# A change to a kernel

A Trainium2 kernel in raw Bass. Each change is traced through the code before it is run; then its result is given, and at the end why.

## The inputs

From the reference program:

~~~python
kernel_name = 'mk_early_fusion_d1_tok_img1024_r4_4831ce'
~~~

The reference program's inputs, by name, type and shape:

~~~text
x: float32 [16, 3, 96, 96]
txt: float32 [16, 32, 256]
L0_tok_cls_token: float32 [1, 1, 256]
L0_tok_cls_pos_embedding: float32 [1, 1, 256]
L0_tok_ln1_g: float32 [768]
L0_tok_ln1_b: float32 [768]
L0_tok_W: float32 [768, 256]
L0_tok_bias: float32 [256]
L0_tok_ln2_g: float32 [256]
L0_tok_ln2_b: float32 [256]
L0_attn_wq: float32 [256, 256]
L0_attn_wk: float32 [256, 256]
L0_attn_wv: float32 [256, 256]
L0_ffn_shared_up: float32 [1, 256, 1024]
L0_ffn_shared_down: float32 [1, 1024, 256]
L0_ffn_routed_up: float32 [8, 256, 1024]
L0_ffn_routed_down: float32 [8, 1024, 256]
L0_ffn_router_w: float32 [256, 8]
~~~

## The kernel

This version passes the check below. Parts that the changes do not touch are left out, as marked.

~~~python
from contextlib import ExitStack
import concourse.bass as bass
from concourse import mybir
F32 = mybir.dt.float32
F32R = mybir.dt.float32r
I32 = mybir.dt.int32
U32 = mybir.dt.uint32
ALU = mybir.AluOpType
ACT = mybir.ActivationFunctionType
AX = mybir.AxisListType
P = 128
NB, NPATCH, NTXT, D, F, NE = 16, 36, 32, 256, 1024, 8
# ... lines 13 to 15 left out
EPS = 1e-5
KD = D // P
KF = F // P
TOK, NTOK = 96, 6
SHORT = NB * NPATCH % P
TROWS = [SHORT] + [P] * (NB * NPATCH // P)
NPT = len(TROWS)
FIRST = [sum(TROWS[:i]) for i in range(NPT)]
AROWS = [SHORT + 1] + TROWS[1:]
KP = PATCH // P
GB = 4
NG = NB // GB
GT = GB * SEQ
QSCALE = 1.0 / 16.0
NT = -(-T // P)
TPAD = NT * P
ROWS = [min(P, T - P * i) for i in range(NT)]
LAG = 3
SG = 3
NSG = NT // SG
SN = SG * P
# ... lines 37 to 43 stand in the diff
GROUPS_OF = [-(-min(SN * (q + 1), T) // GT) for q in range(NSG)]
FREE_ROWS = 13
EMPTY_AT = 4
S_VALID, S_RANK, S_THR, S_TILE = 0, NT, NT + NE, NT + NE + CAP
S_TOK = S_TILE + TILES
S_SPARE = S_TOK + NT
S_ONE = S_SPARE + 1
NSMALL = S_ONE + NE
def fusion_layer(nc, patches, txt, cls_token, cls_pos, ln1_gb, tok_w, tok_bias, ln2_g, ln2_b,
                 wq, wk, wv, w_up, w_dn, router_w, c_mats, c_small, c_pe, c_rope, out):
    ctx = ExitStack()
    early = ExitStack()
    shared = ExitStack()
    def sb(name, shape, dt=F32, where=ctx, side="left"):
        return where.enter_context(nc.sbuf_tensor(name, shape, dt, side=side))
    def sem(name):
        return ctx.enter_context(nc.semaphore(name))
    xn_d = nc.dram_tensor("normalized_tokens", [T + P, D], F32).ap()
    base_d = nc.dram_tensor("residual_tokens", [T, D], F32).ap()
    with ctx:
        mats = sb("mats", [P, 3, P])
# ... lines 65 to 68 left out
        stage = sb("stage", [P, 2, UPW])
# ... lines 70 to 74 left out
        eplace = sb("eplace", [1, TILES], I32)
        ekeep = sb("ekeep", [1, 2, TILES])
        ytab = sb("ytab", [1, 2, TILES])
        additions = sb("additions", [1, TILES], I32)
        tend_int = sb("tend_int", [1, NE], I32)
        rw = sb("rw", [P, KD, NE])
        rws = sb("rws", [P, 2, KD, NE], F32R)
        st2 = sb("st2", [SEQ, NG, GB, 6])
        mv2 = sb("mv2", [SEQ, NG, GB, 2])
        rs2 = sb("rs2", [SEQ, NG, GB])
        nb2 = sb("nb2", [SEQ, NG, GB])
        sp2 = sb("sp2", [SEQ, NG, GB])
        token = sb("token", [P, NT])
        slot = sb("slot", [P, 2 * NT])
        lane = sb("lane", [P, 2 * NT])
        mark = sb("mark", [P, 2 * NT])
        turn_count = sb("turn_count", [P, 2 * NT])
        lanes = sb("lanes", [P, P])
        tile_from = sb("tile_from", [P, TILES])
        gate = sb("gate", [P, TILES])
        dest = sb("dest", [P, TILES], I32)
# ... lines 96 to 101 stand in the diff
        before_y = ExitStack()
        hn2 = sb("hn2", [SEQ, 2, GB, D], where=before_y)
        rout = sb("rout", [P, 8, NT * NE], where=before_y)
        rpick = sb("rpick", [P, 2, NT * NE], where=before_y)
        rsel = sb("rsel", [P, (NT + 1) * NE], where=before_y)
        rcmp = sb("rcmp", [P, NE * CAP], where=before_y)
        zero = sb("zero", [P, D], where=before_y)
        sb("gap2", [P, 152], where=before_y)
        base = sb("base", [P, NT, D], where=before_y)
        before_y.close()
        xy_all = sb("xy_all", [P, TILES, D])
        ring0 = early.enter_context(nc.sbuf_tensor("ring0", [P, 2 * EW], F32))
        n = KP * D
        tw = ring0[:, 0:n].rearrange("p (k d) -> p k d", k=KP)
        pe = ring0[:, n:n + NPT * D].rearrange("p (i d) -> p i d", i=NPT)
        n += NPT * D
        wqk = ring0[:, n:n + 2 * KD * D].rearrange("p (w k d) -> p w k d", w=2, k=KD)
        n += 2 * KD * D
        wvs = ring0[:, n:n + KD * D].rearrange("p (k d) -> p k d", k=KD)
        slots12 = ExitStack()
        xp = sb("xp", [P, NPT, PATCH], where=slots12)
# ... lines 123 to 136 left out
        tn = sb("tn", [P, NPT, D], where=slots12)
        xtxt = sb("xtxt", [P, NG, D], where=slots12)
        h = sb("h", [SEQ, NB, D], where=slots12)
        vv = sb("vv", [SEQ, 2, GB, D], where=slots12)
        slots12.close()
        sb("slots12", [P, 4 * EW], where=early)
        turned = ExitStack()
        lturn = sb("lturn", [NE, TPAD], where=turned)
        turned.close()
        in_lane = sb("in_lane", [P, 2 * NT, P], where=early)
        above = sb("above", [P, 2 * NT, TILES], where=early)
        in_tile = sb("in_tile", [P, 2 * NT, TILES], where=early)
        told = sb("told", [P, 2 * NT, 2, TILES], where=early)
        tok = ExitStack()
        xT = sb("xT", [P, 2, KP, P], where=tok)
        tt = sb("tt", [P, NPT, D], where=tok)
        vecs = sb("vecs", [P, 2, D], where=tok)
        biasr = sb("biasr", [1, D], where=tok)
        tst = sb("tst", [P, 2 * NPT, 12], where=tok)
        tmv = sb("tmv", [P, 2 * NPT, 2], where=tok)
# ... lines 157 to 163 stand in the diff
        shared.close()
        hgT = sb("hgT", [P, 2, 2, KF, P], F32R, side="right")
        ps = ctx.enter_context(nc.psum_tensor("ps", [P, 8, 512], F32))
        patches_in = [sem(f"patches_in{i}") for i in range(NPT)]
        tok_w_in, tok_vec_in, consts_in = sem("tok_w_in"), sem("tok_vec_in"), sem("consts_in")
        attn_w_in, cls_in, router_in = sem("attn_w_in"), sem("cls_in"), sem("router_in")
        s_dve = sem("dve_chain")
        s_pool = sem("pool_chain")
        half_ready = sem("half_ready")
        t_stats, t_rstd, t_shift = sem("t_stats"), sem("t_rstd"), sem("t_shift")
        t_normed, t_tr, t_aff, t_gain = sem("t_normed"), sem("t_tr"), sem("t_aff"), sem("t_gain")
        t_mm, t_stats2, t_rstd2, t_done = sem("t_mm"), sem("t_stats2"), sem("t_rstd2"), sem("t_done")
        bias_in, pe_ready, ones_ready = sem("bias_in"), sem("pe_ready"), sem("ones_ready")
        first_in = sem("first_in")
        pe_in, rope_in, text_in = [sem(f"pe_in{i}") for i in range(NPT)], sem("rope_in"), sem("text_in")
        rows_of_text_in = sem("rows_of_text_in")
        x_stats, x_rstd, x_normed = sem("text_stats"), sem("text_rstd"), sem("text_normed")
        img_in = [sem(f"img_in{i}") for i in range(NPT)]
        a_stats, a_rstd, a_normed, a_tr, a_hT = (sem(n) for n in ("a_stats", "a_rstd", "a_normed", "a_tr", "a_hT"))
        a_norm_in, a_low, a_whi, a_w = sem("a_norm_in"), sem("a_low"), sem("a_whi"), sem("a_w")
        a_qk, a_rope, a_v, a_vs = (sem(n) for n in ("a_qk", "a_rope", "a_v", "a_vs"))
        a_scores, a_sub, a_exp, a_pT, a_pTs = (sem(n) for n in ("a_scores", "a_sub", "a_exp", "a_pT", "a_pTs"))
        a_pv, a_h2 = sem("a_pv"), sem("a_h2")
        f_shift = sem("f_shift")
        f_stats, f_rstd, f_normed, f_base, f_tr, f_hi, f_lo = (
            sem(n) for n in ("f_stats", "f_rstd", "f_normed", "f_base", "f_tr", "f_hi", "f_lo"))
        pads, rws_ready, logits = sem("pads"), sem("rws_ready"), sem("logits")
        l_turned, l_taken = sem("l_turned"), sem("l_taken")
        r_sub, r_exp, r_mask, r_prefix, r_tiles = (
            sem(n) for n in ("r_sub", "r_exp", "r_mask", "r_prefix", "r_tiles"))
        r_told, r_table_mm, r_table = sem("r_told"), sem("r_table_mm"), sem("r_table")
        xn_out = [sem(f"xn_out{i}") for i in range(2)]
        base_kept, base_in = sem("base_kept"), [sem(f"base_in{q}") for q in range(NSG)]
        trash_in = sem("trash_in")
        rows_in = [sem(f"rows_in{i}") for i in range(4)]
        p_high = sem("p_high")
        slot_free = sem("slot_free")
        empty_row = sem("empty_row")
        w_in = [sem(f"w_in{i}") for i in range(2)]
        w_free, w_ready = sem("w_free"), sem("w_ready")
        s_up, s_act, s_lo, s_down, s_base = (sem(n) for n in ("s_up", "s_act", "s_lo", "s_down", "s_base"))
        x_in = [sem(f"x_in{i}") for i in range(2)]
        x_tr, x_hi, x_lo = sem("x_tr"), sem("x_hi"), sem("x_lo")
        e_up, e_act, e_tr, e_hi, e_lo = (sem(n) for n in ("e_up", "e_act", "e_tr", "e_hi", "e_lo"))
        ffn_done, y_ready, y_out = sem("ffn_done"), sem("y_ready"), sem("y_out")
        r_additions = sem("r_additions")
        base_out, rows_free = sem("base_out"), sem("rows_free")
        def parts_of(i):
            p, parts = FIRST[i], []
            while p < FIRST[i] + TROWS[i]:
                n = min(NPATCH - p % NPATCH, FIRST[i] + TROWS[i] - p)
                parts.append((p // NPATCH, p % NPATCH, p - FIRST[i], n))
                p += n
            return parts
        def runs_of(i):
            runs = []
            for b, first, row, n in parts_of(i):
                if runs and n == NPATCH and runs[-1][4] == NPATCH:
                    runs[-1][1] += 1
                else:
                    runs.append([b, 1, first, row, n])
            return runs
        LAST_TILE = [max(i for i in range(NPT) if FIRST[i] < GB * NPATCH * (g + 1)) for g in range(NG)]
# ... lines 227 to 245 left out
        LANES, TABLE, TABLE_AT = 128, 256, 15
# ... lines 247 to 259 left out
        def _(sp):
# ... lines 261 to 301 left out
            def load_base(q):
                i0, i1 = SG * q, min(SG * (q + 1), T // P)
# ... lines 304 to 323 left out
            sp.dma_start(base[0:ROWS[NT - 1], NT - 1, :], base_d[P * (NT - 1):T, :]).then_inc(base_in[NSG - 1], 16)
            def store_base(q):
                i0, i1 = SG * q, min(SG * (q + 1), T // P)
                sp.wait_ge(s_base, SG * (q + 1))
                sp.dma_start(out[P * i0:P * i1, :].rearrange("(i p) d -> p i d", p=P), base[:, i0:i1, :]).then_inc(base_out, 16)
            def place_rows(t):
                sp.wait_ge(rows_in[t % 4], 16 * (t // 4 + 1))
                if t >= 2:
                    sp.wait_ge(x_tr, t - 1)
                sp.dma_start(xg[:, t % 2, :], xy_all[:, t, :]).then_inc(x_in[t % 2], 16)
            store_base(0)
            place_rows(0)
            place_rows(1)
            store_base(1)
            store_base(2)
            sp.dma_start(out[P * (NT - 1):T, :], base[0:ROWS[NT - 1], NT - 1, :]).then_inc(base_out, 16)
            for t in range(2, TILES):
                place_rows(t)
            sp.wait_ge(y_out, 16 * TILES)
        @block.gpsimd
        def _(pool):
            link_count = [0]
            def link(ins):
                link_count[0] += 1
                ins.then_inc(s_pool, 1)
                pool.wait_ge(s_pool, link_count[0])
            def load_weights(n):
                if n < 2 * NX:
                    if n >= 2:
                        pool.wait_ge(w_free, n - 1)
                    pool.dma_start(stage[:, n % 2, :], (w_up, w_dn)[n % 2][n // 2, :, :]).then_inc(w_in[n % 2], 16)
            def tiles_before(x):
                return pool.value_load(tend_int[0:1, x - 1:x], min_val=0, max_val=TILES)
            def split(x, part, c0, c1):
                pool.wait_ge(w_in[part], 16 * (x + 1))
                hi, lo = (ring[:, x % RING, v, UPW * part + c0:UPW * part + c1] for v in range(2))
                link(nc.gpsimd.tensor_scalar(hi, stage[:, part, c0:c1], 1.0, 0.0, ALU.mult, ALU.add))
                return nc.gpsimd.tensor_tensor(lo, stage[:, part, c0:c1], hi.bitcast(F32), ALU.subtract)
            def turn_done(x):
                pool.wait_ge(w_free, 2 * x + 2)
                pool.sem_inc(w_ready, 4)
            def prepare_half(x, part, c0=0, c1=UPW):
# ... lines 366 to 372 stand in the diff
                    return
                last.then_inc(w_free, 1)
                if part == 1:
                    turn_done(x)
                load_weights(2 * x + part + 2)
            link(nc.gpsimd.memset(half_neg[:, :], -0.5))
            pool.sem_inc(half_ready, 1)
            pool.dma_start(tt[SHORT:SHORT + 1, 0, :], cls_token).then_inc(cls_in, 16)
            pool.dma_start(pe[SHORT:SHORT + 1, 0, :], cls_pos).then_inc(cls_in, 16)
            nc.gpsimd.memset(trs[:, :], 1.0).then_inc(ones_ready, 1)
            nc.gpsimd.memset(hT_n[:, :, :, T:TPAD].bitcast(F32), 0.0).then_inc(pads, 1)
            def root(o, i, n, done):
                nc.gpsimd.tensor_tensor(o, i, half_neg[0:n, 0:o.shape[-1]], ALU.pow).then_inc(done, 1)
            def attention_root(i):
                pool.wait_ge(a_stats, i + 1)
                r = AROWS[i]
                root(ars[0:r, i:i + 1], amv[0:r, i, 1:2], r, a_rstd)
            def text_norm():
                pool.wait_ge(x_stats, 1)
                root(xrs[:, :], xmv[:, :, 1], P, x_rstd)
                pool.wait_ge(x_rstd, 1)
                for j in range(NG):
                    nc.gpsimd.tensor_scalar(xtxt[:, j, :], xtxt[:, j, :], xmv[:, j, 0:1], xrs[:, j:j + 1], ALU.subtract,
# ... lines 396 to 417 left out
            PIECE = UPW // 4
            def piece(x, n):
                part, k = n // 4, n % 4
                last = split(x, part, PIECE * k, PIECE * (k + 1))
                if k == 3:
                    last.then_inc(w_free, 1)
                    if part == 1:
                        turn_done(x)
                    load_weights(2 * x + part + 2)
# ... lines 427 to 436 left out
            load_weights(0)
# ... lines 438 to 444 left out
            load_weights(1)
# ... lines 446 to 467 left out
            piece(1, 0)
            piece(1, 1)
            flat_root(2)
            piece(1, 2)
            piece(1, 3)
            flat_root(3)
            for n in range(4, 8):
                piece(1, n)
            def gather_rows(t0, t1):
                for t in range(t0, t1):
                    if t >= 4:
                        pool.wait_ge(rows_in[t % 4], 16 * (t // 4))
                    pool.indirect_dma_start(
                        xy_all[:, t, :], None, xn_d,
                        bass.IndirectOffsetOnAxis(ap=dest[:, t:t + 1].bitcast(U32), axis=0)).then_inc(rows_in[t % 4], 16)
            def add_rows(t0, t1):
                for t in range(t0, t1):
                    if t >= 1:
                        pool.wait_ge(y_out, pool.value_load(additions[0:1, t:t + 1], min_val=16, max_val=16 * TILES))
                        pool.sem_inc(rows_free, 1)
# ... lines 488 to 505 stand in the diff
            prepare_half(4, 0)
            gather_rows(15, 17)
            prepare_half(4, 1)
            gather_rows(17, 19)
            add_rows(0, 1)
            prepare_half(5, 0)
            gather_rows(19, 21)
            add_rows(1, 2)
            prepare_half(5, 1)
            gather_rows(21, 23)
            add_rows(2, 3)
            prepare_half(6, 0)
            gather_rows(23, 25)
            prepare_half(6, 1)
            add_rows(3, 4)
            prepare_half(7, 0)
            add_rows(4, 5)
            prepare_half(7, 1)
            add_rows(5, 6)
            prepare_half(8, 0, 0, UPW // 2)
            add_rows(6, 8)
            prepare_half(8, 0, UPW // 2, UPW)
            add_rows(8, 10)
            prepare_half(8, 1, 0, UPW // 2)
            add_rows(10, 11)
            prepare_half(8, 1, UPW // 2, UPW)
            add_rows(11, TILES)
        @block.scalar
        def _(act):
# ... lines 535 to 558 left out
            def attention_copy(k):
                act.wait_ge(a_tr, k + 1)
                for o, i in placings(k, 0):
                    last = nc.scalar.activation(o, i, ACT.Copy)
                last.then_inc(a_hT, 1)
            def attention_values(g):
# ... lines 565 to 567 left out
                nc.scalar.activation(vv[:, g % 2, :, :].rearrange("p (a b) d -> p a (b d)", a=2),
                                     ps[0:SEQ, 6:8, :], ACT.Copy).then_inc(a_vs, 1)
# ... lines 570 to 577 left out
            def attention_probs(g):
# ... lines 579 to 581 left out
                nc.scalar.activation(prT[:, :, :], ps[0:SEQ, 6, 0:GT].rearrange("p (b s) -> p b s", b=GB),
                                     ACT.Copy).then_inc(a_pTs, 1)
# ... lines 584 to 592 left out
            def flat_base(g):
                for b in range(GB):
                    last = nc.scalar.activation(h[:, GB * g + b, :], h[:, GB * g + b, :], ACT.Identity,
                                                bias=nb2[:, g, b:b + 1], scale=sp2[:, g, b:b + 1])
                last.then_inc(f_base, 1)
            def flat_high(g):
                act.wait_ge(f_tr, g + 1)
                for c in range(KD):
                    nc.scalar.activation(hT_n[:, 0, c, GT * g:GT * (g + 1)], flat_ps(g, c), ACT.Copy).then_inc(f_hi, 1)
# ... lines 602 to 624 left out
            attention_norm(4)
            attention_values(0)
            attention_copy(8)
            for g in range(NG):
                attention_exp(g)
                attention_probs(g)
                if g >= 1:
                    flat_norm(g - 1)
                if g + 1 < NG:
                    attention_values(g + 1)
                if 1 <= g < NG - 1:
                    flat_high(g - 1)
                    flat_base(g - 1)
            def shared_act(n0, n1):
                for n in range(n0, n1):
                    act.wait_ge(s_up, n + 1)
                    up = ps[:, up_bank[n % 2], 0:SN]
                    if n >= HB:
                        act.wait_ge(s_down, n - HB + 1)
                    nc.scalar.activation(hid[:, n % HB, 0, :], up, ACT.Gelu)
                    nc.scalar.activation(up, up, ACT.Gelu).then_inc(s_act, 1)
# ... lines 646 to 659 stand in the diff
            flat_base(2)
            shared_act(3, 4)
            flat_norm(3)
            shared_act(4, 5)
            logits_copy(0)
            flat_high(3)
# ... lines 666 to 680 stand in the diff
                    act.wait_ge(e_up, 2 * s + 2)
                nc.scalar.activation(xgT[:, c, 0, :, :], ps[:, 4, 0:KD * P].rearrange("p (k t) -> p k t", k=KD),
                                     ACT.Copy).then_inc(x_hi, 1)
            for s in (-2, -1):
                x_high(s, s % 2, first=True)
            def step(s, c, first=False, x=True, up=True, tr=True):
                if x:
                    x_high(s, c, first)
                if up:
                    if not (first and s < 1):
                        act.wait_ge(e_tr, 2 * s)
                    for half in range(2):
                        act.wait_ge(e_up, 2 * s + (3 + half))
                        nc.scalar.activation(hg[:, 1 - c, 512 * half:512 * (half + 1)], ps[:, hidden_bank + half, :],
                                             ACT.Gelu).then_inc(e_act, 1)
                if tr:
                    if not (first and s < 2):
                        act.wait_ge(ffn_done, s)
                    for half in range(2):
                        act.wait_ge(e_tr, 2 * s + (1 + half))
                        nc.scalar.activation(hgT[:, c, 0, 4 * half:4 * half + 4, :],
                                             ps[:, turned_bank + half, :].rearrange("p (k t) -> p k t", k=4),
                                             ACT.Copy).then_inc(e_hi, 1)
            run_steps(act, step)
        @block.tensor
        def _(te):
            def transpose(o, i, n):
                return nc.tensor.transpose(o, i, ident[0:n, 0:n])
            def ring_place(turn):
                return nc.s_assert_within(turn % 4, 0, RING - 1,
                                          skip_runtime_bounds_check_because="eplace is made of a place in the ring")
# ... lines 712 to 794 left out
            def flat_transposes(g):
# ... lines 796 to 799 left out
                elif g == 3:
# ... lines 801 to 819 left out
            def router(q):
# ... lines 821 to 825 left out
                split_product(ps[0:NE, 7, 0:SN],
                              [([rws[:, v, c, :] for v in range(2)],
                                [hT_n[:, v, c, SN * q:SN * (q + 1)] for v in range(2)])
                               for c in range(KD)]).then_inc(l_turned, 1)
            def router_turn():
                te.wait_ge(l_taken, NSG)
                for i in range(NT):
                    last = transpose(ps[:, 7, SN + NE * i:SN + NE * (i + 1)], lturn[:, P * i:P * (i + 1)], NE)
                last.then_inc(logits, 1)
            def shared_up(n0, n1):
                for n in range(n0, n1):
                    q, f = n // KF, n % KF
# ... lines 838 to 840 left out
                    split_product(ps[:, up_bank[n % 2], 0:SN],
                                  [([ring[:, 0, v, F * c + P * f:F * c + P * (f + 1)] for v in range(2)],
                                    [hT_n[:, v, c, SN * q:SN * (q + 1)] for v in range(2)]) for c in range(KD)]
                                  ).then_inc(s_up, 1)
            def shared_down(n0, n1):
                for n in range(n0, n1):
                    q, f = n // KF, n % KF
# ... lines 848 to 851 left out
                    elif f == 0:
                        te.wait_ge(s_base, SG * q)
                    for j in range(SG):
                        a = [hid[:, n % HB, v, P * j:P * (j + 1)] for v in range(2)]
                        b = [ring[:, 0, v, UPW + D * f:UPW + D * (f + 1)] for v in range(2)]
                        for m, (x, y) in enumerate(((0, 0), (0, 1), (1, 0))):
                            last = nc.tensor.matmul(ps[:, down_bank[j], 0:D], a[x], b[y], start=f == 0 and m == 0,
                                                    stop=f == KF - 1 and m == 2)
# ... lines 860 to 895 left out
            te.wait_ge(w_ready, 4)
# ... lines 897 to 919 left out
            shared_steps(10, TABLE_AT)
# ... lines 921 to 926 left out
            last.then_inc(r_table_mm, 1)
            shared_steps(TABLE_AT, NSG * KF)
            te.wait_ge(r_tiles, 1)
            first_turn = te.value_load(eplace[0:1, 0:1], min_val=4, max_val=4 * NX + RING)
            for n in range(NSG * KF - LAG, NSG * KF):
                shared_down(n, n + 1)
                if n + 1 < NSG * KF:
                    x_transposes(n + 1 - NSG * KF, (n + 1 - NSG * KF) % 2, first=True)
            te.wait_ge(s_down, NSG * KF)
            te.sem_inc(ffn_done, 1)
            def step(s, c, first=False, x=True, up=True, tr=True):
                if x:
                    x_transposes(s, c, first)
                if up:
# ... lines 941 to 943 left out
                    else:
                        turn = te.value_load(eplace[0:1, bass.ds(s + 1, 1)], min_val=4, max_val=4 * NX + RING)
                    te.wait_ge(w_ready, turn + 1)
                    place = ring_place(turn)
                    w = ring[:, bass.ds(place, 1), :, :].rearrange("p a v n -> p (a v) n")
# ... lines 949 to 966 left out
                if not (first and s < 1):
# ... lines 968 to 970 left out
                    turn = te.value_load(eplace[0:1, bass.ds(s - 1, 1)], min_val=4, max_val=4 * NX + RING)
                    place = ring_place(turn)
                    w = ring[:, bass.ds(place, 1), :, :].rearrange("p a v n -> p (a v) n")
                    split_product(ps[:, 5, 0:D],
                                  [([hgT[:, 1 - c, v, k, :] for v in range(2)],
                                    [w[:, v, UPW + D * k:UPW + D * (k + 1)] for v in range(2)])
                                   for k in range(KF)]).then_inc(ffn_done, 1)
            run_steps(te, step)
        @block.vector
        def _(dve):
# ... lines 981 to 999 left out
            def tok_stats2(i):
# ... lines 1001 to 1008 left out
                v.scalar_tensor_tensor(out=tt[0:r, i, :], in0=o, scalar=tmv[0:r, n, 0:1], in1=vecs[0:r, 0, :],
                                       op0=ALU.subtract, op1=ALU.mult).then_inc(t_gain, 1)
# ... lines 1011 to 1040 left out
            def attention_low(k):
                dve.wait_ge(a_hT, k + 1)
                for (o, i), (high, _) in zip(placings(k, 1), placings(k, 0)):
                    last = v.tensor_tensor(o, i, high.bitcast(F32), ALU.subtract)
                last.then_inc(a_low, 1)
            def attention_weights():
                dve.wait_ge(a_whi, 1)
                v.tensor_tensor(wqk2[:, 1, :, :, :], wqk[:, :, :, :], wqk2[:, 0, :, :, :].bitcast(F32), ALU.subtract)
                v.tensor_tensor(wv2[:, 1, :, :], wvs[:, :, :], wv2[:, 0, :, :].bitcast(F32),
                                ALU.subtract).then_inc(a_w, 1)
# ... lines 1051 to 1059 left out
            def attention_rope(g):
                v.tensor_tensor(qk[:, 0, :, :], qk[:, 0, :, :], ps[:, 4:6, 0:GT], ALU.add)
                v.tensor_tensor(qk[:, 1, :, :], qk[:, 1, :, :], ps[:, 2:4, 0:GT], ALU.subtract).then_inc(a_rope, 1)
# ... lines 1063 to 1095 left out
            def flat_low(g):
                cols = slice(GT * g, GT * (g + 1))
                for c in range(KD):
                    dve.wait_ge(f_hi, KD * g + c + 1)
                    last = v.tensor_tensor(hT_n[:, 1, c, cols], flat_ps(g, c), hT_n[:, 0, c, cols].bitcast(F32), ALU.subtract)
# ... lines 1101 to 1150 left out
            v.tensor_tensor(rws[:, 1, :, :], rw[:, :, :], rws[:, 0, :, :].bitcast(F32), ALU.subtract).then_inc(rws_ready, 1)
            def shared_parts(n0, n1):
                for n in range(n0, n1):
                    dve.wait_ge(s_act, n + 1)
                    v.tensor_tensor(hid[:, n % HB, 1, :], ps[:, up_bank[n % 2], 0:SN], hid[:, n % HB, 0, :].bitcast(F32),
                                    ALU.subtract).then_inc(s_lo, 1)
            def shared_end(i0, i1):
                for i in range(i0, i1):
                    dve.wait_ge(s_down, KF * (i // SG + 1))
                    dve.wait_ge(base_in[i // SG], 16 * (1 + i // SG // (NSG - 1)))
                    r = ROWS[i]
                    v.tensor_tensor(base[0:r, i, :], base[0:r, i, :], ps[0:r, down_bank[i % SG], 0:D], ALU.add).then_inc(s_base, 1)
            for g in range(NG):
                attention_softmax(g)
                if g >= 1:
                    flat_stats(g - 1)
                attention_sums(g)
                if g + 1 < NG:
                    attention_turn(g + 1)
                if g >= 1:
                    flat_shift(g - 1)
                if g + 1 < NG:
                    attention_rope(g + 1)
                if g == NG - 1:
                    shared_parts(0, 1)
                attention_end(g)
                if 1 <= g < NG - 1:
                    flat_low(g - 1)
            flat_stats(3)
            shared_parts(1, 2)
            flat_low(2)
            shared_parts(2, 3)
            flat_shift(3)
# ... lines 1184 to 1189 stand in the diff
            dve.wait_ge(logits, 1)
            lg = n3(ps[:, 7, SN:SN + NT * NE])
            link(v.tensor_reduce(rsm[:, 0, :], lg, AX.X, ALU.max))
            v.tensor_tensor(n3(rout[:, 0, :]), lg, over_e(rsm[:, 0, :]), ALU.subtract).then_inc(r_sub, 1)
            dve.wait_ge(r_exp, 1)
            link(v.tensor_reduce(rsm[:, 1, :], n3(rout[:, 1, :]), AX.X, ALU.add))
            link(v.reciprocal(rsm[:, 2, :], rsm[:, 1, :]))
            link(v.tensor_tensor(n3(rout[:, 2, :]), n3(rout[:, 1, :]), over_e(rsm[:, 2, :]), ALU.mult))
            shared_parts(6, 7)
            for k in range(2):
                pk, gk = rout[:, 2 + k, :], rsm[:, 3 + k, :]
                pick = rpick[:, k, :]
                link(v.tensor_reduce(gk, n3(pk), AX.X, ALU.max))
                link(v.tensor_tensor(n3(rout[:, 4, :]), n3(pk), over_e(gk), ALU.is_equal))
                link(v.tensor_tensor(n3(rout[:, 4, :]), n3(rout[:, 4, :]), rank, ALU.mult))
                link(v.tensor_reduce(rsm[:, 5 + k, :], n3(rout[:, 4, :]), AX.X, ALU.max))
                link(v.tensor_tensor(n3(pick), over_e(rsm[:, 5 + k, :]), rank, ALU.is_equal))
                if k == 0:
                    link(v.scalar_tensor_tensor(out=rout[:, 3, :], in0=pick, scalar=-2.0, in1=pk,
                                                op0=ALU.mult, op1=ALU.add))
                    shared_parts(7, 8)
            link(v.tensor_tensor(rsel[:, 0:NE * NT], rpick[:, 0, :], rpick[:, 1, :], ALU.add))
            v.memset(rsel[:, NE * NT:], 0.0)
            v.tensor_tensor(n3(rsel[:, 0:NE * NT]), n3(rsel[:, 0:NE * NT]),
                            over_e(small[:, S_VALID:S_VALID + NT]), ALU.mult).then_inc(r_mask, 1)
# ... lines 1215 to 1220 stand in the diff
            c3 = rcmp[:, :].rearrange("p (e k) -> p e k", k=CAP)
            link(v.tensor_tensor(c3, rtab[:, 0, :].unsqueeze(2).to_broadcast([P, NE, CAP]),
                                 small[:, S_THR:S_THR + CAP].unsqueeze(1).to_broadcast([P, NE, CAP]), ALU.is_gt))
            link(v.tensor_reduce(rtab[:, 1, :], c3, AX.X, ALU.add))
            link(v.tensor_tensor_scan(rtab[:, 2, :], small[:, S_ONE:S_ONE + NE], rtab[:, 1, :], 0.0, ALU.mult, ALU.add))
            link(v.tensor_scalar(unused[:, :], rtab[:, 2, NE - 1:NE], -1.0, float(TILES), ALU.mult, ALU.add))
            link(v.tensor_scalar(rtab[:, 2, EMPTY_AT:], rtab[:, 2, EMPTY_AT:], unused[:, :], None, ALU.add))
            link(v.tensor_tensor(rtab[:, 3, :], rtab[:, 2, :], rtab[:, 1, :], ALU.subtract))
            link(v.tensor_scalar(rtab[:, 3, :], rtab[:, 3, :], float(P), None, ALU.mult))
# ... lines 1230 to 1235 stand in the diff
            link(last)
            link(v.tensor_copy(tend_int[:, :], rtab[0:1, 2, :]))
            TO = 2 * NT
            link(v.tensor_tensor(above[:, :, :], slot[:, :].unsqueeze(2).to_broadcast([P, TO, TILES]),
                                 tile_from[:, :].unsqueeze(1).to_broadcast([P, TO, TILES]), ALU.is_ge))
            link(v.tensor_reduce(turn_count[:, :], above[:, :, :], AX.X, ALU.add))
# ... lines 1242 to 1247 stand in the diff
                                 token[:, :].unsqueeze(1).to_broadcast([P, 2, NT]),
                                 lane[:, :].rearrange("p (k n) -> p k n", k=2), ALU.subtract))
            v.tensor_tensor(told[:, :, 0, :], in_tile[:, :, :], mark[:, :].unsqueeze(2).to_broadcast([P, TO, TILES]), ALU.mult)
# ... lines 1251 to 1259 stand in the diff
            link(v.tensor_reduce(etab[:, :], e3, AX.X, ALU.add))
            link(v.tensor_scalar(etab[:, :], etab[:, :], float(NE - 1), None, ALU.min))
            link(v.tensor_scalar(ekeep[:, 0, :], etab[0:1, :], float(RING - 1), float(-RING), ALU.is_ge, ALU.mult))
            link(v.tensor_scalar(ekeep[:, 1, :], etab[0:1, :], float(2 * RING - 1), float(-RING), ALU.is_ge, ALU.mult))
            link(v.tensor_tensor(ekeep[:, 0, :], ekeep[:, 0, :], ekeep[:, 1, :], ALU.add))
            link(v.tensor_scalar(ekeep[:, 1, :], etab[0:1, :], 5.0, 5.0, ALU.mult, ALU.add))
            v.tensor_tensor(eplace[:, :], ekeep[:, 0, :], ekeep[:, 1, :], ALU.add).then_inc(r_tiles, 1)
            tile_no = small[0:1, S_TILE:S_TILE + TILES]
            link(v.tensor_tensor(e3[0:1], e3[0:1], rtab[0:1, 2, :].unsqueeze(1).to_broadcast([1, TILES, NE]), ALU.mult))
            link(v.tensor_reduce(ytab[:, 0, :], e3[0:1], AX.X, ALU.max))
            first = rtab[0:1, 2, EMPTY_AT - 1:EMPTY_AT]
            link(v.tensor_tensor(unused[0:1, :], unused[0:1, :], first, ALU.add))
            link(v.tensor_scalar(ytab[:, 1, :], tile_no, unused[0:1, :], None, ALU.min))
            link(v.scalar_tensor_tensor(out=ytab[:, 1, :], in0=tile_no, scalar=first, in1=ytab[:, 1, :],
                                        op0=ALU.is_ge, op1=ALU.mult))
            link(v.tensor_tensor(ytab[:, 0, :], ytab[:, 0, :], ytab[:, 1, :], ALU.max))
            v.tensor_scalar(additions[:, :], ytab[:, 0, :], 1.0, 16.0, ALU.max, ALU.mult).then_inc(r_additions, 1)
            dve.wait_ge(r_table_mm, 1)
# ... lines 1278 to 1308 stand in the diff
                if tr:
                    for half in range(2):
                        dve.wait_ge(e_hi, 2 * s + (1 + half))
                        v.tensor_tensor(hgT[:, c, 1, 4 * half:4 * half + 4, :],
                                        ps[:, turned_bank + half, :].rearrange("p (k t) -> p k t", k=4),
                                        hgT[:, c, 0, 4 * half:4 * half + 4, :].bitcast(F32),
                                        ALU.subtract).then_inc(e_lo, 1)
                if not (first and s < 1):
                    dve.wait_ge(ffn_done, s + 1)
                    v.tensor_scalar(xy_all[:, bass.ds(s - 1, 1), :].rearrange("p a d -> p (a d)"), ps[:, 5, 0:D],
                                    gate[:, bass.ds(s - 1, 1)], None, ALU.mult).then_inc(y_ready, 1)
            run_steps(dve, step)
def kernel(**inputs):
    import numpy as np
    import concourse.bacc as bacc
    from concourse.bass_utils import run_bass_kernel_spmd
    a = {k.removeprefix("L0_"): np.asarray(v) for k, v in inputs.items()}
    f32 = np.float32
    side, ps = 6, 16
    patches = a["x"].reshape(NB, 3, side, ps, side, ps).transpose(0, 2, 4, 3, 5, 1).reshape(NB * NPATCH, PATCH)
# ... lines 1329 to 1346 left out
    arrays = {
# ... lines 1348 to 1351 left out
        "w_up": up.reshape(NX, KD, P, F).transpose(0, 2, 1, 3).reshape(NX, P, UPW),
        "w_dn": down.reshape(NX, KF, P, D).transpose(0, 2, 1, 3).reshape(NX, P, UPW),
# ... lines 1354 to 1364 left out
~~~

## The check

Each version is built for the chip and then run in the instruction-level simulator with its race detector on. The run must end, and the outputs must be finite and agree with the reference within bounds. A version can fail by a data race, a semaphore race, a deadlock, NaN or inf, wrong values, a read of memory that it has not written, or a refusal by the build. The simulator fills memory that was never written with NaN and refuses most reads of bytes that still belong to an earlier tile. The race detector takes semaphore waits and drains, with what follows from them, as order. Queue order serves between TensorE's matmuls and transposes, except in the row-tile case below; on another engine it does not order a compute instruction's write after an earlier compute instruction's read, whatever the distance. It also counts as data races, when nothing orders them, two engines on one PSUM bank and 32-partition quadrant, reads included; two matmuls from different row tiles of one tiling mode into one bank and quadrant; and two Pool instructions in which different Q7 cores both read or both write the same 16 partitions, the cores being counted from each operand's start partition. A wait on an engine's compute instruction covers its earlier compute instructions. Most reads of SBUF or PSUM bytes last written under another tensor's name are refused, padding included.

## Change 1, to the kernel above

~~~diff
--- before.py
+++ after.py
@@ -37,7 +37,7 @@
 TILES = (2 * T - 1) // P + NE
 CAP = -(-T // P)
 RING = 4
-HB = 5
+HB = 4
 EW = 2 * KD * F
 UPW = KD * F
 NX = NE + 1
@@ -96,6 +96,9 @@
         turning = ExitStack()
         qk = sb("qk", [P, 2, 2, GT], where=turning)
         turning.close()
+        sharing = ExitStack()
+        hid = sb("hid", [P, HB, 2, SN], F32R, where=sharing)
+        sharing.close()
         xgT = sb("xgT", [P, 2, 2, KD, P], F32R)
         hg = sb("hg", [P, 2, F])
         xg = sb("xg", [P, 2, D])
@@ -157,7 +160,6 @@
         trs = sb("trs", [P, 2 * NPT], where=tok)
         tnb = sb("tnb", [P, NPT], where=tok)
         tok.close()
-        hid = sb("hid", [P, HB, 2, SN], F32R, where=early)
         early.close()
         ring = sb("ring", [P, RING, 2, EW], F32R)
         hT_n = sb("hT_n", [P, 2, KD, TPAD], F32R, shared, "right")
@@ -366,7 +368,7 @@
                 if x > RING and part == 0 and c0 == 0:
                     pool.wait_ge(ffn_done, tiles_before(x - RING) + 1)
                     pool.sem_inc(slot_free, 1)
-                elif x in (RING - 1, RING) and part == 0:
+                elif x == RING and part == 0:
                     pool.wait_ge(ffn_done, 1)
                 last = split(x, part, c0, c1)
                 if c1 < UPW:
@@ -488,18 +490,18 @@
                     pool.wait_ge(y_ready, t + 1)
                     pool.indirect_dma_start(out, bass.IndirectOffsetOnAxis(ap=dest[:, t:t + 1].bitcast(U32), axis=0),
                                             xy_all[:, t, :], None, compute_op=ALU.add).then_inc(y_out, 16)
+            load_weights(6)
             pool.wait_ge(r_table, 1)
             pool.wait_ge(trash_in, 32)
             for n in range(2):
                 pool.wait_ge(xn_out[n], 16 * (NG // 2))
-            gather_rows(0, 6)
-            load_weights(6)
-            gather_rows(6, 10)
+            gather_rows(0, 4)
             load_weights(7)
             turn_done(2)
-            gather_rows(10, FREE_ROWS)
-            prepare_half(3, 0)
-            prepare_half(3, 1)
+            gather_rows(4, FREE_ROWS)
+            load_weights(8)
+            load_weights(9)
+            turn_done(3)
             pool.wait_ge(base_out, 16 * (NSG + 1))
             pool.wait_ge(r_additions, 1)
             gather_rows(13, 15)
@@ -646,14 +648,16 @@
             def logits_copy(q):
                 act.wait_ge(l_turned, q + 1)
                 nc.scalar.activation(lturn[:, SN * q:SN * (q + 1)], ps[0:NE, 7, 0:SN], ACT.Copy).then_inc(l_taken, 1)
-            def expert_high(n):
+            def expert_high(x, n):
                 part, k = n // 4, n % 4
                 if k == 0:
-                    act.wait_ge(w_in[part], 16 * 3)
-                if n == 0:
+                    act.wait_ge(w_in[part], 16 * (x + 1))
+                if n == 0 and x == 2:
                     act.wait_ge(base_kept, 16 * NG)
+                elif n == 0:
+                    act.wait_ge(r_table_mm, 1)
                 c = slice(UPW * part + 512 * k, UPW * part + 512 * (k + 1))
-                nc.scalar.activation(ring[:, 2, 0, c], stage[:, part, 512 * k:512 * (k + 1)], ACT.Copy).then_inc(p_high, 1)
+                nc.scalar.activation(ring[:, x, 0, c], stage[:, part, 512 * k:512 * (k + 1)], ACT.Copy).then_inc(p_high, 1)
             shared_act(0, 2)
             flat_high(2)
             shared_act(2, 3)
@@ -666,15 +670,14 @@
             shared_act(5, 6)
             logits_copy(1)
             logits_copy(2)
+            flat_base(3)
             act.wait_ge(r_sub, 1)
             nc.scalar.activation(rout[:, 1, :], rout[:, 0, :], ACT.Exp).then_inc(r_exp, 1)
             shared_act(6, 8)
-            flat_base(3)
-            shared_act(8, 11)
-            for n in range(8):
-                shared_act(11 + n, 12 + n)
-                expert_high(n)
-            shared_act(19, NSG * KF)
+            for x in (2, 3):
+                for n in range(8):
+                    shared_act(8 * (x - 1) + n, 8 * (x - 1) + n + 1)
+                    expert_high(x, n)
             def x_high(s, c, first=False):
                 act.wait_ge(x_tr, s + 3)
                 if not (first and s < 0):
@@ -1184,6 +1187,14 @@
             shared_parts(3, 5)
             flat_low(3)
             shared_parts(5, 6)
+            def expert_low(x, n):
+                part, k = n // 4, n % 4
+                dve.wait_ge(p_high, 8 * (x - 2) + n + 1)
+                c = slice(UPW * part + 512 * k, UPW * part + 512 * (k + 1))
+                last = v.tensor_tensor(ring[:, x, 1, c], stage[:, part, 512 * k:512 * (k + 1)],
+                                       ring[:, x, 0, c].bitcast(F32), ALU.subtract)
+                if k == 3:
+                    last.then_inc(w_free, 1)
             n3 = lambda a: a.rearrange("p (n e) -> p n e", e=NE)
             over_e = lambda a: a.unsqueeze(2).to_broadcast([P, NT, NE])
             rank = small[:, S_RANK:S_RANK + NE].unsqueeze(1).to_broadcast([P, NT, NE])
@@ -1215,6 +1226,7 @@
             shared_parts(8, 9)
             shared_end(0, SG)
             shared_parts(9, 10)
+            expert_low(2, 0)
             dve.wait_ge(r_prefix, 1)
             link(v.tensor_copy(rtab[:, 0, :], ps[:, 6, NE * NT:NE * (NT + 1)]))
             v.tensor_scalar(lanes[:, :], ps[:, 6, LANES:LANES + P], -float(P), None, ALU.add)
@@ -1230,6 +1242,7 @@
             link(v.tensor_tensor(n3(rout[:, 5, :]), n3(ps[:, 6, 0:NE * NT]),
                                  rtab[:, 3, :].unsqueeze(1).to_broadcast([P, NT, NE]), ALU.add))
             shared_parts(10, 11)
+            expert_low(2, 1)
             for k in range(2):
                 link(v.tensor_tensor(rout[:, 6 + k, :], rout[:, 5, :], rpick[:, k, :], ALU.mult))
                 last = v.tensor_reduce(slot[:, NT * k:NT * (k + 1)], n3(rout[:, 6 + k, :]), AX.X, ALU.add)
@@ -1242,6 +1255,7 @@
             link(v.scalar_tensor_tensor(out=lane[:, :], in0=turn_count[:, :], scalar=-float(P), in1=slot[:, :],
                                         op0=ALU.mult, op1=ALU.add))
             shared_parts(11, 12)
+            expert_low(2, 2)
             v.tensor_copy(in_tile[:, :, TILES - 1:], above[:, :, TILES - 1:])
             v.tensor_tensor(in_tile[:, :, 0:TILES - 1], above[:, :, 0:TILES - 1], above[:, :, 1:TILES], ALU.subtract)
             link(v.tensor_tensor(mark[:, :].rearrange("p (k n) -> p k n", k=2),
@@ -1251,9 +1265,13 @@
             v.tensor_tensor(told[:, :, 1, :], in_tile[:, :, :],
                             rsm[:, 3:5, :].rearrange("p k n -> p (k n)").unsqueeze(2).to_broadcast([P, TO, TILES]), ALU.mult)
             shared_parts(12, 13)
+            expert_low(2, 3)
             v.tensor_tensor(in_lane[:, :, :], lanes[:, :].unsqueeze(1).to_broadcast([P, TO, P]),
                             lane[:, :].unsqueeze(2).to_broadcast([P, TO, P]), ALU.is_equal).then_inc(r_told, 1)
-            shared_parts(13, TABLE_AT)
+            shared_parts(13, 14)
+            expert_low(2, 4)
+            shared_parts(14, TABLE_AT)
+            expert_low(2, 5)
             e3 = ecmp[:, :].rearrange("p (t e) -> p t e", e=NE)
             link(v.tensor_tensor(e3, small[:, S_TILE:S_TILE + TILES].unsqueeze(2).to_broadcast([P, TILES, NE]),
                                  rtab[:, 2, :].unsqueeze(1).to_broadcast([P, TILES, NE]), ALU.is_ge))
@@ -1278,31 +1296,25 @@
             v.tensor_copy(gate[:, :], ps[:, 6, TABLE + TILES:TABLE + 2 * TILES])
             v.tensor_scalar(dest[:, :], ps[:, 6, TABLE:TABLE + TILES], small[:, S_SPARE:S_SPARE + 1], None,
                             ALU.add).then_inc(r_table, 1)
-            def expert_low(n):
-                part, k = n // 4, n % 4
-                dve.wait_ge(p_high, n + 1)
-                c = slice(UPW * part + 512 * k, UPW * part + 512 * (k + 1))
-                last = v.tensor_tensor(ring[:, 2, 1, c], stage[:, part, 512 * k:512 * (k + 1)],
-                                       ring[:, 2, 0, c].bitcast(F32), ALU.subtract)
-                if k == 3:
-                    last.then_inc(w_free, 1)
             shared_parts(TABLE_AT, TABLE_AT + 1)
-            for n in range(8):
-                expert_low(n)
-                if n < 2:
-                    shared_parts(TABLE_AT + 1 + n, TABLE_AT + 2 + n)
-                elif n == 2:
-                    shared_end(SG, 2 * SG)
-                else:
-                    shared_parts(TABLE_AT + n, TABLE_AT + 1 + n)
+            expert_low(2, 6)
+            expert_low(2, 7)
+            shared_parts(TABLE_AT + 1, TABLE_AT + 3)
+            expert_low(3, 0)
+            shared_parts(TABLE_AT + 3, TABLE_AT + 4)
+            shared_end(SG, 2 * SG)
+            for n in range(1, 6):
+                expert_low(3, n)
+                shared_parts(TABLE_AT + 3 + n, TABLE_AT + 4 + n)
             def x_low(s, c, first=False):
                 dve.wait_ge(x_hi, s + 3)
                 v.tensor_tensor(xgT[:, c, 1, :, :], ps[:, 4, 0:KD * P].rearrange("p (k t) -> p k t", k=KD),
                                 xgT[:, c, 0, :, :].bitcast(F32), ALU.subtract).then_inc(x_lo, 1)
-            shared_parts(3 * KF - 1, 3 * KF)
             for s in (-2, -1):
                 x_low(s, s % 2, first=True)
             shared_end(2 * SG, NT)
+            expert_low(3, 6)
+            expert_low(3, 7)
             def step(s, c, first=False, x=True, up=True, tr=True):
                 if x:
                     x_low(s, c, first)
~~~

### Trace

1. Hunks in order.
- `HB` 5 to 4: slots of `hid`, the `s_down` wait in `shared_act`.
- `hid` is allocated in a stack `sharing` that closes at once, just before `xgT`, `hg`, `xg`.
- The old `hid` in `early` is removed.
- `prepare_half`: the `ffn_done >= 1` wait is kept for `x == RING` only.
- Pool: `load_weights(6)` moves ahead of the `r_table` wait. `prepare_half(3, *)` becomes `load_weights(8)`, `load_weights(9)`, `turn_done(3)`. Touches `stage`, `w_in`, `w_free`, `w_ready`.
- `expert_high(x, n)` on ACT writes `ring[:, x, 0]`, with a new wait on `r_table_mm` for x = 3.
- ACT order: `flat_base(3)` comes earlier; `shared_act` 8..23 interleaves with 16 `expert_high` calls.
- DVE: `expert_low(x, n)` writes `ring[:, x, 1]` and is spread through the routing code and the tail.

2. Constants. NG = 4. `S_TOK`, `store_base(0..2)` and `base_out` at `16 * (NSG + 1)` with four stores give NSG = 3, NT = 9, SN = 384, 24 shared steps. TABLE_AT = 15, UPW = 2048, EW = 4096. `gather_rows(23, 25)` gives TILES = 25.

3. HB against LAG. Step n on ACT waits `s_up >= n+1` and `s_down >= n-3`, that is down step n-4. The tail loop runs downs 21..23 after `shared_steps`, so down m is issued about step m+3. Down n-4 then sits at step n-1, before up n. No cycle from this alone. The body of `shared_steps` is left out.

4. The new place of `hid`. It is 4 × 2 × 384 × 4 = 12288 B. It starts where `qk` starts and where `xgT` then starts, since `turning.close()` and `sharing.close()` both free to the same point. `xgT` is 2 × 2 × 2 × 128 × 4 = 4096 B, `hg` is 8192 B. So `hid` covers exactly `xgT` and `hg`; `xg` is clear. Each slot is 3072 B: slot 0 is bytes 0..3071, slot 1 is 3072..6143. `xgT[:, 0]` is 0..2047 (high 0..1023, low 1024..2047) and `xgT[:, 1]` is 2048..4095 (high 2048..3071, low 3072..4095).

5. Is `qk` finished before `hid` is first written? ACT runs `attention_exp(3)` and `attention_probs(3)` before `shared_act(0, 2)`; the scores and probabilities they consume come after TensorE's reads of `qk`. Their wait lines are left out. DVE's `shared_parts(0, 1)` waits `s_act >= 1`, which follows those ACT waits. Nothing printed breaks this.

6. Is `hid` finished before `xgT` is written? The last users: n = 20 slot 0, 21 slot 1, 22 slot 2, 23 slot 3. TensorE tail: down 21, `x_transposes(-2, 0)`, down 22, `x_transposes(-1, 1)`, down 23. `x_high(-2, 0)` waits `x_tr >= 1` and writes bytes 0..1023, slot 0. That wait is on a TensorE instruction after downs 20 and 21, and covers them. `x_high(-1, 1)` waits `x_tr >= 2` and writes 2048..3071, still slot 0. `x_low(-2)` waits `x_hi >= 1`, bytes 1024..2047. `x_low(-1)` waits `x_hi >= 2` and writes 3072..4095, slot 1, last read by down 21, covered through `x_tr >= 2`. DVE's read of slot 0 and 1 high parts precedes the downs that use their low parts; that `s_lo` wait is left out. Closed as far as printed.

7. `hg` overlays slots 1..3. Its first write, in ACT's `step`, waits `e_up >= 2s+3+half`. `e_up` comes from TensorE's `step`, after `te.wait_ge(s_down, NSG * KF)`. Down 23 is covered. After that `hid` is never read.

8. `w_free` count. Before: 0..3 by experts 0 and 1, then 5, 6 by expert 2, then 7, 8 by expert 3. Now `expert_low(2,3)` gives 5, `(2,7)` 6, `(3,3)` 7, `(3,7)` 8. `load_weights(6)` waits 5, (7) waits 6, (8) waits 7, (9) waits 8, `turn_done(3)` waits 8. One engine increments in this span, so each value has one source. `prepare_half(4, 0)` continues with 9 and `load_weights(10)`. ACT's reads of `stage` are covered: `expert_low` waits `p_high >= 8(x-2)+n+1`. `w_in[part] >= 64` for x = 3 matches loads 6 and 7, the fourth on each half.

9. Ring slot 2 is written earlier. `expert_high(2, 0)` waits `base_kept >= 64`, which needs `flat_base(3)`; that now precedes it on ACT. The condition is the one that guards the `slots12` region, and loads 4 and 5 are issued in left-out lines, from `piece(1, 3)` and `piece(1, 7)`. No new overlap shown.

10. Ring slot 3 overlays `in_lane`, `above`, `in_tile`, `told`, which follow `slots12`. The removed guard was `ffn_done >= 1`, needed while `hid` lay there. `expert_high(3, 0)` waits `r_table_mm >= 1`, after the matmuls that read `in_lane` and `told`. DVE's reads of `above` and `in_tile` precede `r_told`'s increment. `lturn` was read by `router_turn`, earlier on TensorE. The ACT write is to an F32R tensor as for slot 2. Closed by that wait.

11. Cycle in the routing span? `expert_low(2, k)` needs ACT step 8+k, and DVE has issued parts up to 9+k before each: (2,0) after part 9, (2,5) after 14, (2,7) after 15. ACT step 8+k is then already past `s_act`. `expert_high(2, 0)` needs `base_kept`, stores on SP in left-out lines; they depend on `f_base`, given before `r_exp`. `r_told` needs part 12 only, within TensorE's `shared_steps(10, 15)`. Part 14 precedes the `r_table_mm` wait.

12. Middle and tail. `expert_high(3, 0)` follows ACT step 16 and needs load 6, which waits `w_free >= 5`, from `expert_low(2,3)`, without `r_table`. DVE `shared_parts(16, 18)` needs ACT step 17, behind `expert_high(3,0)`: available. `shared_end(3, 6)` waits `s_down >= 16`, down 15, at about step 18, after part 18. Down 16 needs `s_base >= 6`; ACT step 20 needs `s_down >= 17`. DVE has `expert_low(3,1)` (after ACT step 17), part 19, then onward: fine. `expert_high(3, 4)` needs load 7: Pool passes `r_table`, `gather_rows(0, 4)`, `w_free >= 6`. `r_table` and `w_free >= 6` are given by DVE before part 16. `expert_low(3,5)` precedes part 23 and needs ACT step 21. Parts run 19..23, so all 24 are present.

13. `x_low(-2)` needs `place_rows(0)`, after `store_base(0)` and gather 0: available. ACT's `expert_high(3,7)` precedes `x_high` and waits only on load 7. Pool stalls at `load_weights(9)` until `expert_low(3,7)`, which follows `shared_end(6, 9)`, needing downs through 23. These need `x_in` for tiles 0, 1 and `r_tiles`, none behind the stall. Gathers 4..12 precede it. TensorE's `step` for expert 3 waits `w_ready`, released by `turn_done(3)`.

14. Space. `hid` leaves `early` and overlays existing tensors; nothing grows.

15. Weighing. No printed line gives a race or a cycle. The riskiest new accesses are `x_low(-1)` into `hid` slot 1, closed by `x_tr >= 2` through `x_hi`, and slot 3 of `ring`, closed by `act.wait_ge(r_table_mm, 1)`. Residual risk lies in the left-out waits around `qk` and `shared_steps`. The forecast is a pass.

Verdict before the run: it passes the check (chance of passing: 66 in 100).

### Result

The version failed with a semaphore race.

~~~text
SemaphoreRace: DVE (I-4495) increments semaphore 202:w_free from 4 to 5 and is not ordered after Pool (I-360)'s wait for it >= 4, which can be met by Pool (I-358) (incremented it to 4) and also by this update: on hardware the wait may pass after either.
~~~

## Trying a fix

The message sets DVE's step of `w_free` from 4 to 5 against Pool's wait for 4. That wait is in `turn_done(1)`; Pool's own `piece(1, 7)` supplies the 4. The 5 comes from `expert_low(2, 3)`, which the change moved up among the routing steps. Its chain is `p_high >= 4`, then ACT's `w_in[0] >= 48`, then load 4. Load 4 is issued by `piece(1, 3)`, behind count 3 only, so nothing in that chain follows `piece(1, 7)`. The line that set it off is the earlier call. A repair can put DVE's increment after the fourth one. A DVE wait for `w_free >= 4` just before that call does so and leaves the early placement alone. Counts 6 to 8 follow on DVE itself, and Pool gives 9 only after waiting for 8.

~~~diff
--- before.py
+++ after.py
@@ -1266,4 +1266,5 @@
                             rsm[:, 3:5, :].rearrange("p k n -> p (k n)").unsqueeze(2).to_broadcast([P, TO, TILES]), ALU.mult)
             shared_parts(12, 13)
+            dve.wait_ge(w_free, 4)
             expert_low(2, 3)
             v.tensor_tensor(in_lane[:, :, :], lanes[:, :].unsqueeze(1).to_broadcast([P, TO, P]),
~~~

The increment to 5 now follows the increments that Pool's waits for 4 counted, in `turn_done(1)` and in `load_weights(5)`, and so no longer races. The new wait has no later increment to race with, since 5 is DVE's own. `piece(1, 7)` printed needs nothing that DVE gives later, so a cycle is unlikely. What remains is a second fault hidden behind this one, in the overlays of `hid` or of ring slots 2 and 3. Chance of passing: 77 in 100.

The patched version passed the check.

The run confirms that the one wait removes the race and that the check finds no second fault behind it; the patched version was not run on a chip. The patch cures the fault and moves nothing back. It gives up one overlap: `expert_low(2, 3)` and the `in_lane` comparison after it can no longer run ahead of `piece(1, 7)`. The next DVE step, `shared_parts(13, 14)`, already followed load 5 through ACT's `expert_high(2, 4)`. That no cycle arises also rests on `flat_root`, whose body is left out and whose calls precede `piece(1, 7)` on Pool; the passing run settles it. A wait for `w_in[1] >= 48` before `expert_high(2, 3)` is another place to mend.

## Why change 1 failed

The rule is the check's: an increment that a wait does not count, but that could also meet it, must be ordered after that wait, or after the increments that the wait counted.

Before the change, a chain through ACT gave that order. `shared_parts(16, 17)` preceded `expert_low(3)`. Its `s_act >= 17` followed `expert_high(4)`, whose `w_in[1] >= 48` needs load 5, issued after both of Pool's waits for 4. Now `expert_low(2, 3)` follows `shared_parts(12, 13)`, and ACT step 12 comes just before `expert_high(2, 4)`, so that order is gone.

A chip could be harmed (not run). The Trainium skill's PSUM page says the sequencer waits only for dispatch of earlier instructions. If DVE's increment lands before Pool's last subtract has completed, `w_ready` can be raised early and load 5 can overwrite `stage[:, 1]` under its reader. The printed code does not show how likely that is.

The trace in hindsight. Step 8 went wrong at "One engine increments in this span, so each value has one source." It numbered the increments in their intended order and began the span at value 5. It never asked what orders DVE's first increment after Pool's fourth, although the change moves DVE's earlier.

The printed code shows the gap: `expert_high(2, 0..3)` wait on only `w_in[0]` of the two `w_in` semaphores. Step 11 already had `expert_low(2, k)` after part 9+k. For k = 3 that is `s_act >= 13`, just short of the `w_in[1]` wait in `expert_high(2, 4)`.

Step 15's "No printed line gives a race or a cycle." is therefore false as well. Three other statements are false. In step 8, experts 0 and 1 give values 1..4, not "0..3". In step 11, "up to 9+k before each" fails for k = 7: `expert_low(2, 7)` comes after part 15, as that step's own list says, and ACT step 15 is still covered. In step 9, loads 4 and 5 are not "issued in left-out lines": `load_weights(2 * x + part + 2)` in `piece` and its calls are printed.

To carry over. When a change moves an increment of a semaphore that two engines raise, follow the moved instruction's waits back and confirm that they place it after the other engine's waits for the lower values, or after the increments those waits count. An indirect chain through a third engine may have supplied that order before.
